# A change to a kernel

A Trainium2 kernel in raw Bass. Each change is traced through the code before it is run; then its result is given, and at the end why.

## The inputs

From the reference program:

~~~python
kernel_name = 'mk_gnn_resnorm_d2_gnn_r8_336cfc'
_drawn_inputs = setup_inputs
def setup_inputs(seed: int=0):
    np.random.seed(seed)
    _w = jnp.asarray
    def _rec_inputs():
        import jax
        import jax.numpy as jnp
        _gk = jax.random.key(seed)
        x = -0.000202 + 1 * jax.random.normal(jax.random.fold_in(_gk, 1), (12500, 64), jnp.float32)
        src = jax.random.randint(jax.random.fold_in(_gk, 2), (400000,), 0, 12500, jnp.int32)
        dst = jnp.minimum((12500 * jax.random.uniform(jax.random.fold_in(_gk, 3), (400000,)) ** 2.0).astype(jnp.int32), 99999)
        _o = jnp.argsort(dst, stable=True)
        src = src[_o]
        dst = dst[_o]
        edge_attr_64 = -2.25437e-05 + 0.999858 * jax.random.normal(jax.random.fold_in(_gk, 12), (400000, 64), jnp.float32)
        edge_type_32 = jax.random.randint(jax.random.fold_in(_gk, 13), (400000,), 0, 32, jnp.int32)
        return (x, src, dst, edge_attr_64, edge_type_32)
    x, src, dst, edge_attr_64, edge_type_32 = _rec_inputs()
    def _L0_gnn_setup():
        import jax, jax.numpy as jnp
        import numpy as np
        NEG_SLOPE = 0.01
        N, E, D, R = (12500, 125000, 64, 32)
        key = jax.random.key(seed)
        ks = jax.random.split(key, 8)
        return {'nfeat': jax.random.normal(ks[0], (N, D), dtype=jnp.float32), 'efeat': jax.random.normal(ks[1], (E, D), dtype=jnp.float32), 'src': jax.random.randint(ks[2], (E,), 0, N, dtype=jnp.int32), 'dst': jax.random.randint(ks[3], (E,), 0, N, dtype=jnp.int32), 'etype': jax.random.randint(ks[4], (E,), 0, R, dtype=jnp.int32), 'relation_weight': jax.random.normal(ks[5], (R, D, D), dtype=jnp.float32) * 0.05, 'res_w1': jax.random.normal(ks[6], (D, D), dtype=jnp.float32) * 0.05, 'res_w2': jax.random.normal(ks[7], (D, D), dtype=jnp.float32) * 0.05}
    _L0_gnn_all = _L0_gnn_setup()
    _L0_gnn_in = {k: v for k, v in _L0_gnn_all.items() if k in ('relation_weight', 'res_w1', 'res_w2')}
    del _L0_gnn_all
    def _L1_gnn_setup():
        import jax, jax.numpy as jnp
        import numpy as np
        key = jax.random.key(seed)
        k1, k2, k3 = jax.random.split(key, 3)
        N_SRC, N_DST, E, D = (12500, 12500, 200000, 64)
        h = jax.random.normal(k1, (N_SRC, D), dtype=jnp.float32)
        src_idx = jax.random.randint(k2, (E,), 0, N_SRC, dtype=jnp.int32)
        dst_idx = jax.random.randint(k3, (E,), 0, N_DST, dtype=jnp.int32)
        return {'h': h, 'src_idx': src_idx, 'dst_idx': dst_idx, 'num_src': N_SRC, 'num_dst': N_DST}
    _L1_gnn_all = _L1_gnn_setup()
    _L1_gnn_in = {k: v for k, v in _L1_gnn_all.items() if k in ()}
    del _L1_gnn_all
    return {'x': x, 'src': src, 'dst': dst, 'edge_attr_64': edge_attr_64, 'edge_type_32': edge_type_32, 'L0_gnn_relation_weight': _L0_gnn_in['relation_weight'], 'L0_gnn_res_w1': _L0_gnn_in['res_w1'], 'L0_gnn_res_w2': _L0_gnn_in['res_w2']}
def setup_inputs(seed=0):
    import zlib
    import numpy as np
    out = dict(_drawn_inputs(seed))
    spreads = {}
    factors = {}
    for name, (base, spread) in spreads.items():
        noise = np.random.default_rng([zlib.crc32(name.encode()), seed]).standard_normal(out[name].shape)
        drawn = base * np.exp(spread * noise) if base else spread * noise
        out[name] = jnp.asarray(drawn.astype(out[name].dtype))
    for name, factor in factors.items():
        out[name] = (out[name] * factor).astype(out[name].dtype)
    return out
~~~

## The kernel

This version passes the check below. Parts that the changes do not touch are left out, as marked.

~~~python
import concourse.bass as bass
from concourse import mybir
from contextlib import ExitStack
F32 = mybir.dt.float32
BF16 = mybir.dt.bfloat16
I32 = mybir.dt.int32
U8 = mybir.dt.uint8
ALU = mybir.AluOpType
ACT = mybir.ActivationFunctionType
AX = mybir.AxisListType
P = 128
N, E, D, R = 12500, 400000, 64, 32
T = E // P
G = 25
CHUNKS = T // G
PAIRS = CHUNKS // 2
NB = -(-N // P)
NPAD = NB * P
TAILROWS = N - (NB - 1) * P
GB = 7
GROUPS = NB // GB
PB = 2 * GB
W = D + 1
RW = D + 2
BIG = 1.0e30
EPS = 1.0e-5
SLOPE = 0.01
PAIR_ROWS = R // 2
VECS = 3
KEYS = 4 * R
MT = 5 * G
FAR = 55
TPP = (CHUNKS - FAR) // 5
TILES = P * TPP
WINDOWS = NPAD // 4
STEPS = TILES - 1 + N // 4
K = 15
PER = 6
BLOCKS = PER * FAR
UC = -(-(BLOCKS * K + 1) // P)
KSLOTS, WSLOTS = 4, 3
ALL_TILES = E // MT
# ... lines 43 to 49 stand in the diff
assert PLACES % 2 == 1 and ALL_TILES * MT == E and ALL_TILES % P == 0
assert KEYS == P and BLOCKS * K >= STEPS and FAR % 5 == 0 and FAR % 2 == 1 and PER % 2 == 0 and PER % WSLOTS == 0
def later(count):
    return not (isinstance(count, int) and count == 0)
def in_rows(v, rows, n):
    flat = v if len(v.shape) == 2 else v.rearrange("p w t -> p (w t)")
    return flat[:, 0:rows * (1 + n)].rearrange("p (w t) -> p w t", t=1 + n)
class Steps:
    def __init__(self, engine, sem):
        self.engine, self.sem, self.base, self.n = engine, sem, 0, 0
    def at(self, base):
        self.base, self.n = base, 0
    def then(self, instruction):
        self.n += 1
        instruction.then_inc(self.sem, 1)
        self.engine.wait_ge(self.sem, self.base + self.n)
def node_gathers(pool, pool_past, link_sem, idx, rows, rows_in, table):
    def gather(g, s):
        pool.wait_ge(link_sem, g + 1)
        pool.sem_inc(pool_past, 1)
        for b in range(GB):
            pool.indirect_dma_start(out=rows[:, s, b, :], out_offset=None, in_=table,
                                    in_offset=bass.IndirectOffsetOnAxis(ap=idx[:, s, b:b + 1], axis=0)).then_inc(rows_in[s], 16)
    with pool.Fori(0, GROUPS // 2) as i:
        gather(2 * i, 0)
        gather(2 * i + 1, 1)
def wide_of(v, n=D):
    return v.unsqueeze(2).to_broadcast([P, v.shape[1], n])
def attention_nodes(nc, sb, ps, sem, res_w1, res_w2, x, xs, ident, iota_row, pool_past, node_end, valid, key, tail,
                    count_s, sums0, yf):
    with ExitStack() as c:
        DEEP = 4
        landed = sb(c, "landed_n", [P, DEEP, GB, RW])
        rows = sb(c, "rows_n", [P, PB, RW])
        mask = sb(c, "mask_n", [P, GROUPS // 2, PB * P])
        shifted = sb(c, "shifted_n", [P, GROUPS // 2])
        carry = sb(c, "carry_n", [P, PB, RW])
        carry_max = sb(c, "carry_max", [P, PB])
        no_edge = sb(c, "no_edge", [P, NB])
        ex_in = sb(c, "ex_in_n", [P, 2, PB])
        most = sb(c, "most", [P, PB])
        both = sb(c, "both", [P, PB, 2, D])
        bothT = sb(c, "bothT", [P, 2, GB, P])
        part = sb(c, "part", [P, 2, PB, D])
        z = sb(c, "z", [P, PB, D])
        sq = sb(c, "sq", [P, PB, D])
        eps = sb(c, "eps", [P, 1])
        spare = sb(c, "spare", [P, 2])
        rstd = sb(c, "rstd", [P, PB])
        w_raw = sb(c, "w_raw", [D, 2, D])
        wT = sb(c, "wT", [P, D])
        BANK = 512
        ps_c = ps(c, "ps_c", [P, 2, BANK])
        ps_t = [ps(c, f"ps_t{k}", [P, 4, P]) for k in range(2)]
        ps_o = [ps(c, f"ps_o{k}", [P, 2, BANK]) for k in range(2)]
        ps_w = ps_c[:, 0, 0:D]
        ex = ps_t[1][:, 3, 0:2 * PB].rearrange("p (k b) -> p k b", k=2)
        den = ps_t[1][:, 3, 2 * PB:3 * PB]
        stat = ps_o[1][:, 1, GB * D:GB * D + 4 * PB].rearrange("p (k b) -> p k b", k=4)
        def by_group(v, n):
            return v.rearrange("p (s b) d -> p s b d", s=n)
        def wide_by_group(v, n, width):
            return v.rearrange("p (s b) -> p s b", s=n).unsqueeze(3).to_broadcast([P, n, GB, width])
        def in_banks(v, n, width):
            return v[:, 0:n, 0:GB * width].rearrange("p s (b d) -> p s b d", d=width)
        rows_in = [sem(c, f"rows_in{s}") for s in range(DEEP)]
        rows_ready = sem(c, "rows_ready_n")
        vstep, w_in = sem(c, "vstep_n"), sem(c, "w_in_n")
        mask_ready, carry_mm, carry_ready = sem(c, "mask_ready"), sem(c, "carry_mm"), sem(c, "carry_ready")
        ex_arg, ex_done, eps_ready = sem(c, "ex_arg_n"), sem(c, "ex_done_n"), sem(c, "eps_ready")
        both_ready, both_t, bothT_ready = sem(c, "both_ready"), sem(c, "both_t"), sem(c, "bothT_ready")
        prod, part_ready = sem(c, "prod"), sem(c, "part_ready")
        centred, sq_ready = sem(c, "centred"), sem(c, "sq_ready")
        var_ready, std_ready, y_ready = sem(c, "var_ready"), sem(c, "std_ready"), sem(c, "y_ready")
        w_mm, w_ready = sem(c, "w_mm"), sem(c, "w_ready")
        sqrt_set, exp_set = sem(c, "sqrt_set"), sem(c, "exp_set")
        rstd_ready, xs_done = sem(c, "rstd_ready"), sem(c, "xs_done")
        x_pad, x_in = sem(c, "x_pad_n"), sem(c, "x_in_n")
        pairs = GROUPS // 2
        turns = ((0, 1),) + tuple((g, 2) for g in range(1, GROUPS - 1, 2)) + ((GROUPS - 1, 1),)
# ... lines 130 to 133 left out
        with nc.Block() as block:
# ... lines 135 to 153 left out
            def _(dve):
# ... lines 155 to 191 left out
                def residual(i, g, n):
# ... lines 193 to 202 left out
                    link.then(nc.vector.tensor_reduce(stat[:, 0, 0:nb], z_n, AX.X, ALU.add))
                    link.then(nc.vector.tensor_scalar(stat[:, 0, 0:nb], stat[:, 0, 0:nb], 1.0 / D, None, ALU.mult))
                    nc.vector.tensor_tensor(z_n, z_n, wide_of(stat[:, 0, 0:nb]), ALU.subtract).then_inc(centred, 1)
                def variance(i, g, n):
                    nb = n * GB
                    dve.wait_ge(sq_ready, i + 1)
                    nc.vector.tensor_reduce(stat[:, 1, 0:nb], sq[:, 0:nb, :], AX.X, ALU.add).then_inc(var_ready, 1)
                def normed(i, g, n):
# ... lines 211 to 215 left out
                    nc.vector.tensor_tensor(yf[:, at, :], z[:, 0:nb, :], wide_of(stat[:, 1, 0:nb]), ALU.mult).then_inc(y_ready, 1)
# ... lines 217 to 343 left out
def mean_nodes(nc, sb, ps, sem, xs, iota_row, pool_past, node_end, valid, key, tail, count_d, sums1, out):
    with ExitStack() as c:
# ... lines 346 to 362 left out
        with nc.Block() as block:
# ... lines 364 to 376 left out
                sp.dma_start(out[(NB - 1) * P:N, :], y[0:TAILROWS, 1, GB - 1, :]).then_inc(y_out[1], 16)
                sp.wait_ge(y_out[0], 16 * (GROUPS // 2))
                sp.wait_ge(y_out[1], 16 * (GROUPS // 2 + 1))
            @block.gpsimd
            def _(pool):
                node_gathers(pool, pool_past, staged, idx, rows, rows_in, sums1)
            @block.vector
            def _(dve):
                link = Steps(dve, vstep)
                SETUP, PER_PAIR = 2, 2 * 8
                def stage(g, s):
                    nc.vector.tensor_copy(idx[:, s, :], node_end[:, bass.ds(g * GB, GB)]).then_inc(staged, 1)
                nc.vector.memset(eps[:, :], EPS).then_inc(eps_ready, 1)
                link.then(nc.vector.tensor_copy(shifted[:, :], key[:, :]))
                stage(0, 0)
                stage(1, 1)
                link.then(nc.vector.tensor_copy(ps_valid[:, :], valid[:, :]))
                def masks(g, s, i, last):
                    nc.vector.tensor_scalar(mask[:, s, :], iota_row[:, 0:GB * P], shifted[:, 0:1], None, ALU.is_equal).then_inc(mask_ready, 1)
                    dve.wait_ge(mask_ready, g + 1)
                    link.then(nc.vector.tensor_scalar(shifted[:, :], shifted[:, :], float(-GB * P), None, ALU.add))
                def residual(g, s, i, last):
                    at = bass.ds(g * GB, GB)
                    dve.wait_ge(rows_in[s], 16 * GB * (i + 1))
                    link.then(nc.vector.tensor_tensor(z[:, s, :, :], rows[:, s, :, :], wide_of(ps_valid[:, at]), ALU.mult))
                    if not last:
                        stage(g + 2, s)
                    dve.wait_ge(carry_mm, g + 1)
                    zp = ps_c[s][:, :, :]
                    link.then(nc.vector.tensor_tensor(zp, z[:, s, :, :], zp, ALU.add))
                    link.then(nc.vector.tensor_tensor(zp, zp, wide_of(count_d[:, at]), ALU.mult))
                    link.then(nc.vector.tensor_tensor(zp, zp, xs[:, at, :], ALU.add))
                    link.then(nc.vector.tensor_reduce(stat[:, s, 0, :], zp, AX.X, ALU.add))
                    link.then(nc.vector.tensor_scalar(stat[:, s, 0, :], stat[:, s, 0, :], 1.0 / D, None, ALU.mult))
                    nc.vector.tensor_tensor(zp, zp, wide_of(stat[:, s, 0, :]), ALU.subtract).then_inc(centred, 1)
                def variance(g, s, i, last):
                    dve.wait_ge(sq_ready, g + 1)
                    nc.vector.tensor_reduce(stat[:, s, 1, :], sq[:, s, :, :], AX.X, ALU.add).then_inc(var_ready, 1)
                def normed(g, s, i, last):
                    dve.wait_ge(std_ready, g + 1)
                    link.then(nc.vector.reciprocal(stat[:, s, 3, :], stat[:, s, 2, :]))
                    if later(i):
                        dve.wait_ge(y_out[s], 16 * i)
                    nc.vector.tensor_tensor(y[:, s, :, :], ps_c[s][:, :, :], wide_of(stat[:, s, 3, :]), ALU.mult).then_inc(y_ready, 1)
                def pair(i, last):
                    link.at(SETUP + PER_PAIR * i)
                    for step in (masks, residual, variance, normed):
                        step(2 * i, 0, i, last)
                        step(2 * i + 1, 1, i, last)
                    assert link.n == PER_PAIR, link.n
                pair(0, False)
                with dve.Fori(1, GROUPS // 2 - 1) as i:
                    pair(i, False)
                pair(GROUPS // 2 - 1, True)
            @block.scalar
            def _(act):
                act.wait_ge(eps_ready, 1)
                def squares(g, s):
                    act.wait_ge(centred, g + 1)
                    nc.scalar.activation(sq[:, s, :, :], ps_c[s][:, :, :], ACT.Square).then_inc(sq_ready, 1)
                def deviations(g, s):
                    act.wait_ge(var_ready, g + 1)
                    nc.scalar.activation(stat[:, s, 2, :], stat[:, s, 1, :], ACT.Sqrt, bias=eps[:, 0:1], scale=1.0 / D).then_inc(std_ready, 1)
                with act.Fori(0, GROUPS // 2) as i:
                    for step in (squares, deviations):
                        step(2 * i, 0)
                        step(2 * i + 1, 1)
            @block.tensor
            def _(pe):
                def carries(g, s):
                    pe.wait_ge(mask_ready, g + 1)
                    for b in range(GB):
                        last = nc.tensor.matmul(ps_c[s][:, b, :], mask[:, s, b * P:(b + 1) * P], tail[:, 0:D], start=True, stop=True)
                    last.then_inc(carry_mm, 1)
                with pe.Fori(0, GROUPS // 2) as i:
                    carries(2 * i, 0)
                    carries(2 * i + 1, 1)
def neighbour_sums(nc, sb, ps, sem, src, dst, yf, iota_row, ident, upto, ones, pool_past, head_place, key, tail,
                   tile_rows, place_list, sums1):
    with ExitStack() as c:
# ... lines 457 to 463 stand in the diff
        high_key = sb(c, "high_key", [P, 2, MT], BF16)
        keys = sb(c, "keys_t", [P, 2, 2, P], BF16)
        now = sb(c, "now", [P, PLACES], I32)
        was = sb(c, "was", [P, PLACES], I32)
        nxt = sb(c, "nxt", [P, PLACES], I32)
        place_no = sb(c, "place_no", [P, PLACES])
        node_of = sb(c, "node_of", [P, PLACES])
        same = sb(c, "same_p", [P, PLACES])
        sum_t = sb(c, "sum_t", [P, 2, D])
        run = sb(c, "run_p", [P, 2, D])
        small = sb(c, "small_p", [P, 2])
        low_i = sb(c, "low_i", [P, ALL_TILES // P], I32)
        high_i = sb(c, "high_i", [P, ALL_TILES // P], I32)
        marks = sb(c, "marks_p", [P, PLACES])
        all_p = sb(c, "all_p", [P, PLACES])
        cum = sb(c, "cum_p", [P, PLACES])
        cum_rows = sb(c, "cum_rows", [P, P], I32)
        zeros = sb(c, "zeros_p", [1, 16], I32)
        TILE_OF = ALL_TILES // P
        HALF_ROW = (MT + 1) // 2
        flat = columns[:, 1, :, :].rearrange("p u h -> p (u h)")
        whole = columns[:, 0, :, :].rearrange("p u h -> p (u h)")
        src_i = whole[:, 0:2 * TILE_OF * MT].bitcast(I32)
# ... lines 487 to 493 stand in the diff
        ps_s = [ps(c, f"ps_s{k}", [P, BANK]) for k in range(2)]
        ps_k = [ps(c, f"ps_k{k}", [P, BANK]) for k in range(2)]
        ps_m = ps_u[0][:, 0, 0:3 * P].rearrange("p (k j) -> p k j", k=3)
        ps_list = ps_u[0][0:PLACES, 0, 3 * P:4 * P]
        src_in, list_out, list_in = sem(c, "src_in"), sem(c, "list_out"), sem(c, "list_in")
        table_out, table_dst = sem(c, "table_out"), sem(c, "table_dst")
        iota_ready, zero_ready, hots_ready = sem(c, "iota_ready_p"), sem(c, "zero_ready"), sem(c, "hots_ready_p")
        packed_ready, plan_mm, marks_ready = sem(c, "packed_ready"), sem(c, "plan_mm"), sem(c, "marks_ready_p")
        cum_ready, vstep, place_ready = sem(c, "cum_ready_p"), sem(c, "vstep_p"), sem(c, "place_ready")
        part_ready, rest_ready = sem(c, "part_ready_p"), sem(c, "rest_ready")
        row_in = [sem(c, f"row_in{s}") for s in range(2)]
        key_ready, key_mm, keys_ready = sem(c, "key_ready"), sem(c, "key_mm"), sem(c, "keys_ready_p")
        hot_ready, unit_mm, unit_taken = sem(c, "hot_ready"), sem(c, "unit_mm"), sem(c, "unit_taken")
        sum_mm, run_ready, run_out = sem(c, "sum_mm"), sem(c, "run_ready_p"), sem(c, "run_out")
        pe_past = sem(c, "pe_past_p")
        tile_view = tile_rows.rearrange("(p k) w -> p k w", k=TILE_OF)
        sums_v = sums1.rearrange("(p j) d -> p j d", p=P)
        with nc.Block() as block:
            @block.sync
            def _(sp):
                sp.dma_start(src_i, src.rearrange("(p t) -> p t", p=P)).then_inc(src_in, 16)
                sp.dma_start(tile_rows[:, 2 * HALF_ROW:ROW].bitcast(I32), dst.rearrange("(t e) -> t e", e=MT)).then_inc(table_dst, 16)
                sp.wait_ge(zero_ready, 1)
                sp.dma_start(place_list[0:16].unsqueeze(0), zeros[:, :]).then_inc(list_out, 16)
                sp.dma_start(place_list[16 + P * PLACES:].unsqueeze(0), zeros[:, :]).then_inc(list_out, 16)
                sp.wait_ge(packed_ready, 1)
                sp.dma_start(tile_view[:, :, 0:2 * HALF_ROW], packed[:, :, :, :].rearrange("p k a e -> p k (a e)").bitcast(F32)).then_inc(table_out, 16)
                sp.wait_ge(cum_ready, 2)
                sp.dma_start(place_list[16:16 + P * PLACES].rearrange("(c p) -> c p", p=P), cum_rows[0:PLACES, :]).then_inc(list_out, 16)
                sp.wait_ge(list_out, 48)
                for to, at in ((now, 16), (was, 15), (nxt, 17)):
                    sp.dma_start(to[:, :], place_list[at:at + P * PLACES].rearrange("(p j) -> p j", p=P)).then_inc(list_in, 16)
                sp.wait_ge(run_ready, 1)
                sp.dma_start(sums_v[:, 0:1, :], run[:, 1:2, :]).then_inc(run_out, 16)
                for j in range(1, PLACES, 2):
                    sp.wait_ge(run_ready, j + 2)
                    sp.dma_start(sums_v[:, j:j + 2, :], run[:, :, :]).then_inc(run_out, 16)
                sp.wait_ge(run_out, 16 * (1 + PLACES // 2))
            @block.gpsimd
            def _(pool):
                pool.iota(place_no[:, :], [[1, PLACES]], base=0, channel_multiplier=PLACES,
                          allow_small_or_imprecise_dtypes=True).then_inc(iota_ready, 1)
                pool.wait_ge(list_in, 48)
                pool.sem_inc(pool_past, 1)
                pool.wait_ge(table_out, 16)
                pool.sem_inc(pool_past, 1)
                pool.wait_ge(table_dst, 16)
                pool.sem_inc(pool_past, 1)
                for j in range(PLACES):
                    if j >= 2:
                        pool.wait_ge(key_mm, j - 1)
                        pool.sem_inc(pool_past, 1)
                    pool.indirect_dma_start(out=rows[:, j % 2, :], out_offset=None, in_=tile_rows,
                                            in_offset=bass.IndirectOffsetOnAxis(ap=now[:, j:j + 1], axis=0)).then_inc(row_in[j % 2], 16)
            @block.vector
            def _(dve):
                link = Steps(dve, vstep)
                nc.vector.memset(zeros[:, :], 0).then_inc(zero_ready, 1)
                nc.vector.tensor_copy(iota_two[:, :, :], iota_row[:, 0:P].unsqueeze(2).to_broadcast([P, P, 2]))
                nc.vector.tensor_copy(ident_b[:, :], ident[:, :])
                nc.vector.tensor_scalar(low_i[:, :], head_place[:, :], P - 1, None, ALU.bitwise_and)
                link.then(nc.vector.tensor_scalar(high_i[:, :], head_place[:, :], 7, None, ALU.logical_shift_right))
                nc.vector.tensor_tensor(place_l, iota_row[:, 0:P].unsqueeze(1).to_broadcast([P, TILE_OF, P]),
                                        low_i[:, :].unsqueeze(2).to_broadcast([P, TILE_OF, P]), ALU.is_equal)
                nc.vector.tensor_tensor(place_h, iota_row[:, 0:PLACES].unsqueeze(1).to_broadcast([P, TILE_OF, PLACES]),
                                        high_i[:, :].unsqueeze(2).to_broadcast([P, TILE_OF, PLACES]), ALU.is_equal).then_inc(hots_ready, 1)
                dve.wait_ge(src_in, 16)
                by_tile = src_i.rearrange("p (k e) -> p k e", e=MT)
                digits = digit.rearrange("p (k e) -> p k e", e=MT)
                link.then(nc.vector.tensor_scalar(digits, by_tile, LOW - 1, None, ALU.bitwise_and))
                dve.wait_ge(plan_mm, 1)
                nc.vector.tensor_copy(marks[:, :], ps_m[:, 0, 0:PLACES]).then_inc(marks_ready, 1)
                link.then(nc.vector.tensor_copy(packed[:, :, 0, 0:MT], digits))
                dve.wait_ge(plan_mm, 2)
                link.then(nc.vector.tensor_copy(all_p[:, :], ps_m[:, 2, 0:PLACES]))
                link.then(nc.vector.tensor_tensor_scan(cum[:, :], ones[:, 0:PLACES], all_p[:, :], 0.0, ALU.mult, ALU.add))
                link.then(nc.vector.tensor_tensor(cum[:, :], cum[:, :], all_p[:, :], ALU.subtract))
                nc.vector.tensor_tensor(cum[:, :], cum[:, :], ps_m[:, 1, 0:PLACES], ALU.add).then_inc(cum_ready, 1)
                link.then(nc.vector.tensor_scalar(digits, by_tile, 7, None, ALU.logical_shift_right))
                dve.wait_ge(plan_mm, 3)
                nc.vector.tensor_copy(cum_rows[0:PLACES, :], ps_list).then_inc(cum_ready, 1)
                nc.vector.memset(packed[:, :, :, MT:], 0.0)
                nc.vector.tensor_scalar(packed[:, :, 1, 0:MT], digits, 1.0, None, ALU.add).then_inc(packed_ready, 1)
                dve.wait_ge(part_ready, 1)
                nc.vector.tensor_tensor(yf[:, :, :], yf[:, :, :], parts[:, :, 0, :], ALU.subtract).then_inc(rest_ready, 1)
                dve.wait_ge(list_in, 48)
                dve.wait_ge(iota_ready, 1)
                nc.vector.tensor_tensor(same[:, :], now[:, :], was[:, :], ALU.subtract)
                link.then(nc.vector.tensor_tensor(node_of[:, :], place_no[:, :], now[:, :], ALU.subtract))
                nc.vector.tensor_tensor(small[:, 0:1], nxt[:, PLACES - 1:PLACES], now[:, PLACES - 1:PLACES], ALU.subtract)
                link.then(nc.vector.tensor_scalar(small[:, 1:2], node_of[:, PLACES - 1:PLACES], 5.0, None, ALU.add))
                link.then(nc.vector.tensor_tensor(small[:, 1:2], small[:, 1:2], small[:, 0:1], ALU.mult))
                nc.vector.tensor_scalar(key[:, :], small[:, 1:2], -5.0, None, ALU.add)
                link.then(nc.vector.memset(run[:, 0, :], 0.0))
                def high_keys(j):
                    s = j % 2
                    row = rows[:, s, :]
                    dve.wait_ge(row_in[s], 16 * (j // 2 + 1))
                    nc.vector.scalar_tensor_tensor(out=high_key[:, s, :], in0=row[:, 2 * HALF_ROW:ROW].bitcast(I32), scalar=node_of[:, j:j + 1],
                                                   in1=row[:, HALF_ROW:2 * HALF_ROW].bitcast(BF16)[:, 0:MT], op0=ALU.is_equal,
                                                   op1=ALU.mult).then_inc(key_ready, 1)
                def hots(j, q):
                    n, s, b = QUARTS * j + q, j % 2, q % 2
                    if q == 0:
                        dve.wait_ge(keys_ready, j + 1)
                    if n >= 2:
                        dve.wait_ge(unit_mm, UNITS // QUARTS * (n - 1))
                    for v, (to, first, wide) in enumerate(((hot_l, 0, LOW), (hot_h, 1, NB))):
                        of = keys[0:MT, s, v, q * QU:(q + 1) * QU].rearrange("e (u w) -> e u w", w=2)
                        hot = nc.vector.tensor_tensor(to[0:MT, b, :, :, :],
                                                      iota_two[0:MT, first:first + wide, :].unsqueeze(1).to_broadcast([MT, QU // 2, wide, 2]),
                                                      of.unsqueeze(2).to_broadcast([MT, QU // 2, wide, 2]), ALU.is_equal)
                    hot.then_inc(hot_ready, 1)
# ... lines 607 to 617 stand in the diff
                                                   in1=sum_t[:, 1, :], op0=ALU.mult, op1=ALU.add).then_inc(run_ready, 1)
# ... lines 619 to 624 stand in the diff
                    for q in range(QUARTS):
                        hots(j, q)
                    if j >= 2:
                        combine(j - 2)
                combine(PLACES - 2)
                combine(PLACES - 1)
                dve.wait_ge(run_ready, PLACES)
                nc.vector.tensor_copy(tail[:, 0:D], run[:, 1, :])
            @block.scalar
            def _(act):
                nc.scalar.copy(parts[:, :, 0, :], yf[:, :, :]).then_inc(part_ready, 1)
                act.wait_ge(rest_ready, 1)
                nc.scalar.copy(parts[:, :, 1, :], yf[:, :, :]).then_inc(part_ready, 1)
                def take_keys(j):
                    act.wait_ge(key_mm, j + 1)
                    nc.scalar.copy(keys[0:MT, j % 2, :, :], ps_k[j % 2][0:MT, 0:2 * P].rearrange("e (v u) -> e v u", v=2)).then_inc(keys_ready, 1)
                take_keys(0)
                for j in range(PLACES):
                    if j + 1 < PLACES:
                        take_keys(j + 1)
                    for i in range(UNITS):
                        n = UNITS * j + i
                        if j >= 2 and i == 0:
                            act.wait_ge(sum_mm, j - 1)
                        if j == 0 and i == 0:
                            act.wait_ge(table_out, 16)
                        act.wait_ge(unit_mm, n + 1)
                        nc.scalar.copy(columns[:, j % 2, i * UU:(i + 1) * UU, :].rearrange("p (b u) h -> p b (u h)", b=UB),
                                       ps_u[n % 2][:, :, 0:UU // UB * NB]).then_inc(unit_taken, 1)
            @block.tensor
            def _(pe):
                pe.wait_ge(hots_ready, 1)
                for k in range(TILE_OF):
                    last = nc.tensor.matmul(ps_m[:, 0, 0:PLACES], place_l[:, k, :], place_h[:, k, :], start=k == 0, stop=k == TILE_OF - 1)
                last.then_inc(plan_mm, 1)
                pe.wait_ge(marks_ready, 1)
                nc.tensor.matmul(ps_m[:, 1, 0:PLACES], upto[:, :], marks[:, :], start=True, stop=True)
                nc.tensor.matmul(ps_m[:, 2, 0:PLACES], ones[:, :], marks[:, :], start=True, stop=True).then_inc(plan_mm, 1)
                pe.wait_ge(cum_ready, 1)
                nc.tensor.matmul(ps_list, cum[:, :], ident[:, :], start=True, stop=True).then_inc(plan_mm, 1)
                def turn_keys(j, s):
                    pe.wait_ge(key_ready, j + 1)
                    if not isinstance(j, int) or j >= 2:
                        pe.wait_ge(keys_ready, j - 1)
                    nc.tensor.matmul(ps_k[s][0:MT, 0:P], rows[:, s, 0:HALF_ROW].bitcast(BF16)[:, 0:MT], ident_b[:, :], start=True, stop=True)
                    nc.tensor.matmul(ps_k[s][0:MT, P:2 * P], high_key[:, s, :], ident_b[:, :], start=True, stop=True).then_inc(key_mm, 1)
                def unit(j, i):
                    if not isinstance(j, int) or UNITS * j + i >= 2:
                        pe.wait_ge(unit_taken, UNITS * j + i - 1)
                    if i % (UNITS // QUARTS) == 0:
                        pe.wait_ge(hot_ready, QUARTS * j + i // (UNITS // QUARTS) + 1)
                    b = i // (UNITS // QUARTS) % 2
                    for t in range(UU):
                        u = (i * UU + t) % QU
                        last = nc.tensor.matmul(ps_u[i % 2][:, t // (UU // UB), t % (UU // UB) * NB:(t % (UU // UB) + 1) * NB],
                                                hot_l[0:MT, b, u // 2, :, u % 2], hot_h[0:MT, b, u // 2, :, u % 2], start=True, stop=True)
                    last.then_inc(unit_mm, 1)
                def sums(j, s, h0, h1):
                    if h0 == 0 and (not isinstance(j, int) or j >= 2):
                        pe.wait_ge(run_ready, j - 1)
                    for h in range(h0, h1):
                        last = nc.tensor.matmul(ps_s[s][:, 0:3 * D], columns[:, s, :, h], parts[:, h, :, :].rearrange("p a d -> p (a d)"),
                                                start=h == 0, stop=h == NB - 1)
                    if h1 == NB:
                        last.then_inc(sum_mm, 1)
                def share(i):
                    return 0 if i < 1 else -(-NB * i // (UNITS - 1))
                def group(j, s, first=False, final=False):
                    if not final:
                        turn_keys(j + 1, 1 - s)
                    for i in range(UNITS):
                        unit(j, i)
                        if i and not first:
                            sums(j - 1, 1 - s, share(i - 1), share(i))
                pe.wait_ge(cum_ready, 2)
                turn_keys(0, 0)
                group(0, 0, first=True)
                pe.wait_ge(rest_ready, 2)
                pe.sem_inc(pe_past, 1)
                group(1, 1)
# ... lines 705 to 710 left out
                pe.wait_ge(unit_taken, UNITS * PLACES)
                sums(PLACES - 1, 0, 0, NB)
def gnn_program(nc, x, src, dst, edge_attr, etype, rel_w, res_w1, res_w2, out):
    ctx = ExitStack()
    with ctx:
        def sb(c, name, shape, dt=F32):
            return c.enter_context(nc.sbuf_tensor(name, shape, dt))
# ... lines 718 to 782 left out
        with ExitStack() as c1:
# ... lines 784 to 814 left out
            TILE_OF = T // MT
# ... lines 816 to 843 left out
            first_low = sb(c1, "first_low", [P, TILE_OF], I32)
            first_high = sb(c1, "first_high", [P, TILE_OF], I32)
            node_low = kk[:, :, :].rearrange("p u e -> p (u e)")[:, 0:TILE_OF * P // 2].bitcast(BF16).rearrange("p (k j) -> p k j", j=P)
            node_high = kk[:, :, :].rearrange("p u e -> p (u e)")[:, TILE_OF * P // 2:TILE_OF * (P + NB) // 2].bitcast(BF16).rearrange("p (k j) -> p k j", j=NB)
# ... lines 848 to 862 left out
            tile_at = sb(c1, "tile_at", [P, TILE_OF], I32)
# ... lines 864 to 887 left out
            with nc.Block() as block:
# ... lines 889 to 946 left out
                def _(pool):
# ... lines 948 to 970 left out
                    pool.iota(tile_at[:, :], [[1, TILE_OF]], base=0, channel_multiplier=TILE_OF,
# ... lines 972 to 1011 left out
                def _(pe):
# ... lines 1013 to 1034 left out
                    for k in range(TILE_OF):
                        last = nc.tensor.matmul(ps_n[:, 0, :], node_low[:, k, :], node_high[:, k, :], start=k == 0, stop=k == TILE_OF - 1)
# ... lines 1037 to 1061 left out
                def _(dve):
# ... lines 1063 to 1088 left out
                    nc.vector.tensor_tensor(node_low[:, :, :], iota_row[:, 0:P].unsqueeze(1).to_broadcast([P, TILE_OF, P]),
                                            first_low[:, :].unsqueeze(2).to_broadcast([P, TILE_OF, P]), ALU.is_equal)
                    part(dve, quarters, 3, 4)
                    nc.vector.tensor_tensor(node_high[:, :, :], iota_row[:, 0:NB].unsqueeze(1).to_broadcast([P, TILE_OF, NB]),
                                            first_high[:, :].unsqueeze(2).to_broadcast([P, TILE_OF, NB]), ALU.is_equal).then_inc(hots_ready, 1)
# ... lines 1094 to 1137 left out
                    def search(q):
# ... lines 1139 to 1142 left out
                        nc.vector.tensor_reduce(in_tile[:, at], upto_node[:, :, :], AX.X, ALU.add).then_inc(searched, 1)
# ... lines 1144 to 1203 left out
        with ExitStack() as c2:
# ... lines 1205 to 1214 left out
            BANK = 512
# ... lines 1216 to 1224 left out
            add = sb(c2, "add", [P, W, 1 + G])
# ... lines 1226 to 1231 left out
            after = sb(c2, "after", [P, P])
# ... lines 1233 to 1272 left out
            with nc.Block() as block:
# ... lines 1274 to 1365 left out
                def _(dve):
# ... lines 1367 to 1409 left out
                    def back(c, s, i, link, far=False, t0=0, t1=G, before=G):
# ... lines 1411 to 1441 left out
                        nc.vector.tensor_reduce(att_t, prod[:, t0:t1, :], AX.X, ALU.add).then_inc(att_done, 1)
# ... lines 1443 to 1498 left out
                    def tails():
# ... lines 1500 to 1507 left out
                        plan.then(nc.vector.tensor_reduce(small[:, 2:3], work[:, :], AX.X, ALU.max))
                        nc.vector.tensor_tensor(small[:, 3:4], tail[:, W:RW], small[:, 2:3], ALU.subtract).then_inc(ex_arg, 1)
                        plan.then(nc.vector.tensor_tensor(work[:, :], group[:, :], after[:, :], ALU.mult))
                        plan.then(nc.vector.tensor_reduce(small[:, 0:1], work[:, :], AX.X, ALU.max))
# ... lines 1512 to 1652 left out
        yf = sb(ctx, "yf", [P, NB, D])
        attention_nodes(nc, sb, ps, sem, res_w1, res_w2, x, xs, ident, iota_row, pool_past, node_end, valid, key, tail,
                        count_s, sums0, yf)
        neighbour_sums(nc, sb, ps, sem, src, dst, yf, iota_row, ident, upto, ones, pool_past, head_place, key, tail,
# ... lines 1657 to 1677 left out
~~~

## The check

Each version is built for the chip and then run in the instruction-level simulator with its race detector on. The run must end, and the outputs must be finite and agree with the reference within bounds. A version can fail by a data race, a semaphore race, a deadlock, NaN or inf, wrong values, a read of memory that it has not written, or a refusal by the build. The simulator fills memory that was never written with NaN and refuses most reads of bytes that still belong to an earlier tile. The race detector takes semaphore waits and drains, with what follows from them, as order. Queue order serves between TensorE's matmuls and transposes, except in the row-tile case below; on another engine it does not order a compute instruction's write after an earlier compute instruction's read, whatever the distance. It also counts as data races, when nothing orders them, two engines on one PSUM bank and 32-partition quadrant, reads included; two matmuls from different row tiles of one tiling mode into one bank and quadrant; and two Pool instructions in which different Q7 cores both read or both write the same 16 partitions, the cores being counted from each operand's start partition. A wait on an engine's compute instruction covers its earlier compute instructions. Most reads of SBUF or PSUM bytes last written under another tensor's name are refused, padding included.

## Change 1, to the kernel above

~~~diff
--- before.py
+++ after.py
@@ -43,7 +43,7 @@
 PLACES = -(-(ALL_TILES - 1 + N) // P)
 LOW = P
 ROW = 2 * ((MT + 1) // 2) + MT
-QUARTS, UNITS = 4, 16
+QUARTS, UNITS = 2, 16
 QU, UU = P // QUARTS, P // UNITS
 MADE = "made by the program itself, in these bounds"
 assert T * P == E and NB * P >= N and G * CHUNKS == T and GB * GROUPS == NB and GROUPS % 2 == 0
@@ -457,7 +457,7 @@
         parts = sb(c, "parts", [P, NB, 3, D], BF16)
         columns = sb(c, "columns", [P, 2, P, NB], BF16)
         hot_l = sb(c, "hot_l", [P, 2, QU // 2, LOW, 2], BF16)
-        hot_h = sb(c, "hot_h", [P, 2, QU // 2, NB, 2], BF16)
+        hot_h = yf[:, :, :].rearrange("p b d -> p (b d)").bitcast(BF16).rearrange("p (k u h w) -> p k u h w", k=2, u=QU // 2, h=NB)
         iota_two = sb(c, "iota_two", [P, P, 2], BF16)
         ident_b = sb(c, "ident_b", [P, P], BF16)
         rows = sb(c, "tile_row", [P, 2, ROW])
@@ -487,7 +487,7 @@
         digit = whole[:, 2 * TILE_OF * MT:4 * TILE_OF * MT].bitcast(I32) if 4 * TILE_OF * MT <= P * NB else None
         packed = flat[:, 0:2 * TILE_OF * 2 * HALF_ROW].rearrange("p (k a e) -> p k a e", a=2, e=2 * HALF_ROW)
         place_l = hot_l[:, 0, :, :, :].rearrange("p u c w -> p (u c w)")[:, 0:TILE_OF * P].rearrange("p (k j) -> p k j", j=P)
-        place_h = hot_h[:, 0, :, :, :].rearrange("p u c w -> p (u c w)")[:, 0:TILE_OF * PLACES].rearrange("p (k j) -> p k j", j=PLACES)
+        place_h = hot_l[:, 1, :, :, :].rearrange("p u c w -> p (u c w)")[:, 0:TILE_OF * PLACES].rearrange("p (k j) -> p k j", j=PLACES)
         BANK = 512
         UB = 2
         ps_u = [ps(c, f"ps_u{k}", [P, UB, BANK]) for k in range(2)]
@@ -607,11 +607,9 @@
                 def combine(j):
                     s, slot = j % 2, (j + 1) % 2
                     dve.wait_ge(sum_mm, j + 1)
-                    link.then(nc.vector.tensor_copy(sum_t[:, 0, :], ps_s[s][:, 2 * D:3 * D]))
-                    link.then(nc.vector.tensor_tensor(sum_t[:, 0, :], sum_t[:, 0, :], ps_s[s][:, D:2 * D], ALU.add))
-                    link.then(nc.vector.tensor_tensor(sum_t[:, 1, :], sum_t[:, 0, :], ps_s[s][:, 0:D], ALU.add))
                     if j:
                         dve.wait_ge(run_ready, j)
+                    link.then(nc.vector.tensor_reduce(sum_t[:, 1, :], ps_s[s][:, 0:3 * D].rearrange("p (a d) -> p d a", a=3), AX.X, ALU.add))
                     if j and slot == 0:
                         dve.wait_ge(run_out, 16 * (j // 2 + 1))
                     nc.vector.scalar_tensor_tensor(out=run[:, slot, :], in0=run[:, 1 - slot, :], scalar=same[:, j:j + 1],
@@ -619,6 +617,7 @@
                 high_keys(0)
                 dve.wait_ge(part_ready, 2)
                 nc.vector.tensor_tensor(parts[:, :, 2, :], yf[:, :, :], parts[:, :, 1, :], ALU.subtract).then_inc(rest_ready, 1)
+                dve.wait_ge(rest_ready, 2)
                 for j in range(PLACES):
                     if j + 1 < PLACES:
                         high_keys(j + 1)
~~~

### Trace

1. Hunks in order.
 - QUARTS 4→2 makes QU 64; UU stays 8.
 - `hot_h` becomes a BF16 view of `yf`; `hot_l` grows through QU.
 - `place_h` moves from `hot_h` to `hot_l[:, 1]`.
 - `combine` drops two adds and a copy for one `tensor_reduce` from `ps_s`, placed after the `run_ready` wait.
 - A `dve.wait_ge(rest_ready, 2)` is added before the main loop.

2. Shapes. NB=98, MT=125, ALL_TILES=3200, PLACES=123, TILE_OF=25. `yf` has 98·64·4 = 25088 bytes per partition, or 12544 BF16. The view needs 2·32·98·2 = 12544, so w resolves to 2 exactly. Half of `hot_l` holds 32·128·2 = 8192 elements; `place_l` takes 3200 of half 0 and `place_h` 3075 of half 1. No overlap, no overrun.

3. Space. `hot_l` grows from 16384 to 32768 bytes and the 12544-byte `hot_h` goes: net +3840. The printed buffers of this phase sum to 131112 bytes; `yf` and a [P, 98, 64] `xs` add 50176, giving 181288. The Trainium skill gives about 208 KiB usable, 212992. The remaining shared buffers are left out; those with visible uses (`iota_row` to 14·128 columns, three square matrices, node vectors) are about 11 KB. The exact total cannot be formed, but nothing printed comes near the limit.

4. Does overlaying `yf` destroy live data? Its readers here are ACT's copy to `parts` 0, the DVE subtraction into `yf`, ACT's copy to `parts` 1, and the DVE subtraction into `parts` 2. The first write through `hot_h` is `hots(0, 0)`. Before it DVE waits `part_ready` 2, covering both ACT reads, and now `rest_ready` 2, covering its own last read. Queue order alone would not order that write after the read; the added wait does. The early one-hot `place_h` no longer lies there, so it does not clobber `yf` before the split. `mean_nodes` takes no `yf`; later lines of the caller are left out. Both uses have the tensor name `yf`.

5. `place_h` in `hot_l[:, 1]`: PE reads it in 25 matmuls, the last raising `plan_mm`. DVE waits `plan_mm` 1 well before `hots(0, 1)` overwrites it. `hots_ready` sits on the second one-hot and covers the first. Closed.

6. Slots of the one-hots. n = 2j+q, b = q%2, wait `unit_mm` ≥ 8(n−1).
 - n=0,1: no wait, fresh halves.
 - n=2 (j=1, q=0): `unit_mm` 8, so units 0–7 of j=0, exactly the readers of half 0, are done.
 - n=121: 960, covering chunk 119. n=245 (j=122, q=1): 1952 = 16·122, covering chunk 243.
 PE: unit i uses b = i//8 % 2 and u = (8i+t)%64, waiting `hot_ready` 2j+i//8+1. For i=8 that is u=0.., b=1, `hot_ready` 2j+2. `keys` slices 0:64 and 64:128 match. Both writes fill partitions 0:125 fully; PE reads 0:125.

7. Deadlock from the coarser halves? `hots(j, 1)` needs `unit_mm` 16j, all of group j−1. That group's units need `hots(j−1, ·)`, issued earlier. Its `turn_keys(j)` needs `high_keys(j)`, issued in DVE trip j−1 before the hots. Its `sums(j−2)` waits `run_ready` j−3, so `combine(j−4)`, issued in trip j−2. ACT's drain for chunk j waits `sum_mm` j−1, finished in group j−1. In group j, `sums(j−1)` waits `run_ready` j−2, from `combine(j−3)` in trip j−1. Its input `sum_mm` j−2 comes from group j−2. No cycle. The PE loop lines 705–710 are left out; the printed helpers take j symbolically.

8. Does `keys` get overwritten early? ACT's `take_keys(j+1)` follows `key_mm` j+2, and that matmul follows group j−1, which waited `hot_ready` 2j, so every `hots(j−1)` read is finished. Closed.

9. `combine`. The view "p (a d) -> p d a" is [128, 64, 3] with innermost step 64 fp32, all within one PSUM bank; AX.X sums the three parts into [128, 64] fp32. VectorE may read PSUM as its single tensor input, and the output is fp32 in SBUF. The addition order differs only in rounding.

10. With the link steps gone, is the write of `sum_t[:, 1]` ordered after the previous trip's read? `run_ready` ≥ j stands before the reduce, so `combine(j−1)` has completed. j=0 has no earlier reader. The reduce's link wait orders the following read. `Steps` counts in Python, so fewer increments leave no stale target. `sum_t[:, 0]` is never read.

11. `ps_s` reuse: `sums(j+2)` waits `run_ready` j+1, raised after the linked reduce of j. Other PE writes to `ps_s` meanwhile go to the other `ps_s` tensor, declared one full bank. The `run_out` waits are unchanged: j=1 needs 16, j=3 needs 32.

12. Forecast: no fault found. The riskiest new access is the write of `hot_h` over `yf`, closed by `dve.wait_ge(rest_ready, 2)` after the `part_ready` 2 wait. What remains is unseen space and a possible unseen later use of `yf`.

Verdict before the run: it passes the check (chance of passing: 90 in 100).

### Result

The version passed the check. It also gave the right result on a Trainium2 chip.

## Why change 1 passed

A near version failed with a data race:

~~~text
RaceCondition: Single-core race (core 0)
WRITE(yf) without proper synchronization with prior op READ(yf) which is DVE instruction #4498, but this WRITE is only synchronized with DVE instructions through #4497.
Prior Instruction I-12918 : DVE TensorTensor wait:S[part_ready_p]>=2 out=[dt.bfloat16@parts_set+128:[[18816, 128], [192, 98], [1, 64]]] in=[dt.float32@yf_set:[[6272, 128], [1, 6272]], dt.bfloat16@parts_set+64:[[18816, 128], [192, 98], [1, 64]]] op=AluOpType.subtract  update:S[rest_ready]++1
[cut]
~~~

From that version to this one:

~~~diff
--- before.py
+++ after.py
@@ -608,7 +608,7 @@
                     s, slot = j % 2, (j + 1) % 2
                     dve.wait_ge(sum_mm, j + 1)
-                    link.then(nc.vector.tensor_reduce(sum_t[:, 1, :], ps_s[s][:, 0:3 * D].rearrange("p (a d) -> p d a", a=3), AX.X, ALU.add))
                     if j:
                         dve.wait_ge(run_ready, j)
+                    link.then(nc.vector.tensor_reduce(sum_t[:, 1, :], ps_s[s][:, 0:3 * D].rearrange("p (a d) -> p d a", a=3), AX.X, ALU.add))
                     if j and slot == 0:
                         dve.wait_ge(run_out, 16 * (j // 2 + 1))
@@ -618,4 +618,5 @@
                 dve.wait_ge(part_ready, 2)
                 nc.vector.tensor_tensor(parts[:, :, 2, :], yf[:, :, :], parts[:, :, 1, :], ALU.subtract).then_inc(rest_ready, 1)
+                dve.wait_ge(rest_ready, 2)
                 for j in range(PLACES):
                     if j + 1 < PLACES:
~~~

The easiest place to break is the new `hot_h` view, which lays the one-hots over `yf`. The last reader of `yf` printed in this phase is the DVE subtraction into `parts[:, :, 2, :]`. Soon after it on the same engine, `hots(0, 0)` writes `yf`'s bytes.

Two waits protect them. `dve.wait_ge(part_ready, 2)` covers both scalar copies out of `yf`. `dve.wait_ge(rest_ready, 2)` covers the subtraction's own read. The deciding rule comes from the check: on an engine other than TensorE, queue order does not order a compute instruction's write after an earlier compute instruction's read.

The near version lacked the second wait. Its message names as the prior read a DVE TensorTensor waiting on `part_ready_p`, reading `yf_set`, writing `parts_set+128` and raising `rest_ready`. That is exactly this subtraction, #4498. The unordered write of `yf` was synchronized only through #4497. The write's instruction is cut; it is likely the first `hot_h` comparison.

The other early one-hot, `place_h`, moved into `hot_l[:, 1]`, so it does not overwrite `yf` before the split. Each `hot_h` half is reused only after `unit_mm` reaches 8(n−1), which counts the units that read its previous contents. In the kernel before the change `hot_h` was a tensor of its own, so no write to it touched `yf`.

The trace in hindsight. The forecast was right. Step 4 decided it: it found the subtraction's read and named `dve.wait_ge(rest_ready, 2)`, the line missing when #4498 raced. Recounted, `yf` holds 12544 BF16 elements and the view needs 2·32·98·2 = 12544; the printed buffers sum to 131112 bytes and grow by 3840; n = 245 waits for 1952. Step 3 rested on unseen shared buffers, step 4 on an unseen later use of `yf`, and step 7 on the left-out tensor loop. The pass settles the space and the absence of a deadlock in the simulator; the stated chip run gave the right result too.

To carry over. When a buffer becomes a view over another tensor, find that tensor's last reader and last writer on every engine, the new writer's own included, and check that a wait or an explicit drain, or what follows from them, orders each before the first write through the view.
